# A change to a kernel

A Trainium2 kernel in Tile. Each change is traced through the code before it is run; then its result is given, and at the end why.

## The inputs

From the reference program:

~~~python
kernel_name = 'mk_conv_seq_d2_conv_nhwc512_17ea09'
~~~

The reference program's inputs, by name, type and shape:

~~~text
x: float32 [8, 32, 32, 512]
L0_conv_gn_scale: float32 [512]
L0_conv_gn_bias: float32 [512]
L0_conv_w_qkv: float32 [512, 1536]
L0_conv_b_qkv: float32 [1536]
L0_conv_w_out: float32 [512, 512]
L0_conv_b_out: float32 [512]
L1_conv_ln_g: float32 [512]
L1_conv_ln_b: float32 [512]
L1_conv_wq: float32 [512, 512]
L1_conv_bq: float32 [512]
L1_conv_wv: float32 [512, 512]
L1_conv_bv: float32 [512]
L1_conv_dw_w: float32 [512, 1, 7, 7]
L1_conv_dw_b: float32 [512]
L1_conv_pw_w: float32 [2, 512, 1, 1]
L1_conv_mq_w: float32 [512, 512]
L1_conv_mq_b: float32 [512]
L1_conv_mk_w: float32 [512, 512]
L1_conv_mk_b: float32 [512]
L1_conv_mv_w: float32 [512, 512]
L1_conv_mv_b: float32 [512]
L1_conv_mo_w: float32 [512, 512]
L1_conv_mo_b: float32 [512]
L1_conv_mlp_w: float32 [512, 512]
L1_conv_mlp_b: float32 [512]
~~~

## The kernel

This version passes the check below. Lines that stand in the diff are not repeated here, as marked.

~~~python
from contextlib import ExitStack
import concourse.bass as bass
import concourse.tile as tile
from concourse import mybir
from concourse.bass import ds, ts
from concourse.masks import make_identity
from concourse._compat import with_exitstack
F32 = mybir.dt.float32
I32 = mybir.dt.int32
AF = mybir.ActivationFunctionType
ALU = mybir.AluOpType
AX = mybir.AxisListType
PSUM = bass.MemoryType.PSUM
DRAM = bass.MemoryType.DRAM
P = 128
B = 8
H = W = 32
S = H * W
C = 512
NC = C // P
NT = S // P
QB = 512
NQB = S // QB
NQT = QB // P
NH = 8
HD = 64
NHP = NH // 2
GRP = 16
G = 16
NS = G * G
KS = 7
# ... lines 32 to 118 stand in the diff
    tc: tile.TileContext,
    x: bass.AP,
    gn_scale: bass.AP,
    gn_bias: bass.AP,
    w_qkv: bass.AP,
    b_qkv: bass.AP,
    w_out: bass.AP,
    b_out: bass.AP,
    ln_g: bass.AP,
    ln_b: bass.AP,
    wq: bass.AP,
    bq: bass.AP,
    wv: bass.AP,
    bv: bass.AP,
    dw_w: bass.AP,
    dw_b: bass.AP,
    pw_w: bass.AP,
    mq_w: bass.AP,
    mq_b: bass.AP,
    mk_w: bass.AP,
    mk_b: bass.AP,
    mv_w: bass.AP,
    mv_b: bass.AP,
    mo_w: bass.AP,
    mo_b: bass.AP,
    mlp_w: bass.AP,
    mlp_b: bass.AP,
    out: bass.AP,
):
    nc = tc.nc
    x_tok = x.rearrange("b h w c -> b (h w) c")
# ... lines 150 to 162 stand in the diff
    nc.gpsimd.memset(eps_ln, 1e-5)
    mid = [dram.tile([S, C], F32, tag=f"mid{b}", name=f"mid{b}") for b in range(B)]
    def mm_tile():
        return ps_mm.tile([P, QB], F32, tag="mm", name="mm")
    def load_w(pool, w, name):
        t = pool.tile([P, NC, w.shape[1]], F32, tag=name, name=name)
        nc.sync.dma_start(t, w.rearrange("(c p) o -> p c o", p=P))
        return t
    def load_cols(pool, v, name):
        t = pool.tile([P, v.shape[0] // P], F32, tag=name, name=name)
        with nc.allow_non_contiguous_dma(reason="a vector onto partitions"):
            nc.sync.dma_start(t, v.rearrange("(c p) -> p c", p=P))
        return t
    def load_row(pool, v, name):
        t = pool.tile([P, C], F32, tag=name, name=name)
        nc.sync.dma_start(t, v.partition_broadcast(P))
        return t
    def add_cols(dst, w, vec):
        n = dst.shape[1]
        ps = mm_tile()
        for o in range(n):
            for c in range(NC):
                nc.tensor.matmul(
                    ps[:, o : o + 1],
                    lhsT=w[:, c, ts(o, P)],
                    rhs=vec[:, c : c + 1],
                    start=(c == 0),
                    stop=(c == NC - 1),
                )
        nc.vector.tensor_tensor(dst, ps[:, 0:n], dst, ALU.add)
    def add_row(pool, dst, w, vec):
        rep = pool.tile([P, NC, P], F32, tag="rep", name="rep")
        nc.vector.tensor_copy(rep, vec.unsqueeze(2).to_broadcast([P, NC, P]))
        ps = mm_tile()
        for c in range(NC):
            nc.tensor.matmul(
                ps, lhsT=rep[:, c, :], rhs=w[:, c, :], start=(c == 0), stop=(c == NC - 1)
            )
        nc.vector.tensor_tensor(dst, ps, dst, ALU.add)
    def rstd(dst, var, eps):
        nc.scalar.activation(dst, var, AF.Sqrt, bias=eps)
        nc.vector.reciprocal(dst, dst)
    with ExitStack() as l0:
# ... lines 206 to 217 stand in the diff
            nc.sync.dma_start(wqkv[:, :, ts(i, C)], w_src[:, :, ts(i, C)])
        wout = load_w(wp, w_out, "wout")
        gsc = load_cols(wp, gn_scale, "gsc")
        gbi = load_cols(wp, gn_bias, "gbi")
        bqkv = load_cols(wp, b_qkv, "bqkv")
        bout = load_row(wp, b_out, "bout")
        add_cols(bqkv, wqkv, gbi)
# ... lines 225 to 230 stand in the diff
        ng = P // GRP
        nc.gpsimd.affine_select(
            out=g3, in_=g3, pattern=[[-GRP, ng], [0, GRP]], compare_op=ALU.is_ge,
            fill=0.0, base=0, channel_multiplier=1,
        )
        nc.gpsimd.affine_select(
# ... lines 237 to 319 stand in the diff
                        nc.tensor.matmul(
                            ps[:, ts(i, P)],
                            lhsT=xT[:, c, ts(t0 + i, P)],
# ... lines 323 to 373 stand in the diff
        wqq = wp.tile([P, NC, C], F32, tag="wqq", name="wqq")
        wvk = wp.tile([P, NC, C], F32, tag="wvk", name="wvk")
        wvv = wp.tile([P, NC, C], F32, tag="wvv", name="wvv")
        wo = load_w(wp, mo_w, "wo")
        wm = load_w(wp, mlp_w, "wm")
        bq_row = load_row(wp, bq, "bq_row")
        bo_row = load_row(wp, mo_b, "bo_row")
        bm_row = load_row(wp, mlp_b, "bm_row")
        lng_row = load_row(wp, ln_g, "lng_row")
        lnb_row = load_row(wp, ln_b, "lnb_row")
        bqq = load_cols(wp, mq_b, "bqq")
        bvk = load_cols(wp, mk_b, "bvk")
        bvv = load_cols(wp, mv_b, "bvv")
        dwb = load_cols(wp, dw_b, "dwb")
        dww = wp.tile([P, NC, KS * KS], F32, tag="dww", name="dww")
        nc.sync.dma_start(dww, dw_w.rearrange("(c p) a u v -> p c (a u v)", p=P))
        pww = wp.tile([P, NC, 2], F32, tag="pww", name="pww")
        with nc.allow_non_contiguous_dma(reason="a small weight onto partitions"):
            for o in range(2):
                nc.sync.dma_start(
                    pww[:, :, o], pw_w[o].rearrange("(c p) a b -> p (c a b)", p=P)
                )
        with tc.tile_pool(name="prep", bufs=1) as prep:
            wv_r = load_w(prep, wv, "wv_r")
            mq_r = load_w(prep, mq_w, "mq_r")
            mk_r = load_w(prep, mk_w, "mk_r")
            mv_r = load_w(prep, mv_w, "mv_r")
            lng = load_cols(prep, ln_g, "lng")
            lnb = load_cols(prep, ln_b, "lnb")
            bv_c = load_cols(prep, bv, "bv_c")
            add_cols(bqq, mq_r, load_cols(prep, bq, "bq_c"))
            add_cols(bvk, mk_r, bv_c)
            add_cols(bvv, mv_r, bv_c)
            add_row(prep, bo_row, wo, bvv)
            add_row(prep, bm_row, wm, lnb)
            def transposed(w, name):
                t = prep.tile([P, NC, C], F32, tag=name, name=name)
                for m in range(NC):
                    ps = mm_tile()
                    for c in range(NC):
                        nc.tensor.transpose(ps[:, ts(c, P)], w[:, c, ts(m, P)], ident)
                    nc.scalar.copy(t[:, m, :], ps)
                return t
            def product(dst, aT, b):
                for i in range(NC):
                    ps = mm_tile()
                    for m in range(NC):
                        nc.tensor.matmul(
                            ps, lhsT=aT[:, m, ts(i, P)], rhs=b[:, m, :],
                            start=(m == 0), stop=(m == NC - 1),
                        )
                    nc.scalar.copy(dst[:, i, :], ps)
            wqT = transposed(wq_r, "wqT")
            product(wqq, wqT, mq_r)
            wvT = transposed(wv_r, "wvT")
            product(wvk, wvT, mk_r)
            product(wvv, wvT, mv_r)
            for c in range(NC):
                g = lng[:, c : c + 1]
                nc.vector.tensor_scalar(wm[:, c, :], wm[:, c, :], g, None, ALU.mult)
        refs = wp.tile([P, 2, 2], F32, tag="refs", name="refs")
        pid = wp.tile([P, 1], I32, tag="pid", name="pid")
        rc = wp.tile([P, 2], I32, tag="rc", name="rc")
        nc.gpsimd.iota(pid, pattern=[[0, 1]], base=0, channel_multiplier=1)
        nc.vector.tensor_scalar(rc[:, 0:1], pid, 4, None, ALU.logical_shift_right)
        nc.vector.tensor_scalar(rc[:, 1:2], pid, G - 1, None, ALU.bitwise_and)
        for h in range(2):
            nc.vector.tensor_copy(refs[:, h, :], rc)
# ... lines 442 to 460 stand in the diff
            for i in range(NT):
                stats = work.tile([P, 6], F32, tag="stats", name="stats")
                nc.vector.bn_stats(stats, t[:, i, :])
                nc.vector.bn_aggr(mv[:, i, :], stats)
            rstd(rs, mv[:, :, 1], eps_ln)
            return mv, rs
        def queried(t):
            mv, rs = moments(t)
            hat = work.tile([P, NT, C], F32, tag="hat", name="hat")
            for i in range(NT):
                nc.vector.tensor_scalar(
                    hat[:, i, :], t[:, i, :], mv[:, i, 0:1], rs[:, i : i + 1],
                    ALU.subtract, ALU.mult,
                )
                nc.gpsimd.tensor_tensor(hat[:, i, :], hat[:, i, :], lng_row, ALU.mult)
                nc.gpsimd.tensor_tensor(hat[:, i, :], hat[:, i, :], lnb_row, ALU.add)
            return hat
        def offsets(hat):
            o = work.tile([P, NC, NS], F32, tag="o", name="o", bufs=1)
            for cb in range(NC):
                for par in range(2):
                    ps = mm_tile()
                    for c in range(NC):
                        nc.tensor.matmul(
                            ps,
                            lhsT=hat[:, par * NC + c, ts(cb, P)],
                            rhs=wq_r[:, c, :],
                            start=(c == 0), stop=(c == NC - 1),
                        )
                    nc.vector.tensor_tensor(
                        pad[:, ds(3 + par * (H // 2), H // 2), ds(3, W)],
                        ps.rearrange("p (i j) -> p i j", j=W),
                        bq_row.rearrange("p (i j) -> p i j", j=W),
                        ALU.add,
                    )
                acc = o[:, cb, :].rearrange("p (i j) -> p i j", j=G)
                upper = work.tile([P, G, G], F32, tag="upper", name="upper", bufs=1)
                for u in range(KS):
                    for v in range(KS):
                        tap = dww[:, cb, u * KS + v : u * KS + v + 1]
                        src = pad[:, ds(u, G, 2), ds(v, G, 2)]
                        if u < UPPER:
                            if u == 0 and v == 0:
                                nc.scalar.activation(upper, src, AF.Copy, scale=tap)
                            else:
                                term = work.tile([P, G, G], F32, tag="term", name="term")
                                nc.scalar.activation(term, src, AF.Copy, scale=tap)
                                nc.gpsimd.tensor_tensor(upper, upper, term, ALU.add)
                        elif u == UPPER and v == 0:
                            nc.vector.tensor_scalar(acc, src, tap, None, ALU.mult)
                        else:
                            nc.vector.scalar_tensor_tensor(acc, src, tap, acc, ALU.mult, ALU.add)
                nc.vector.tensor_tensor(acc, acc, upper, ALU.add)
                nc.scalar.activation(o[:, cb, :], o[:, cb, :], AF.Gelu, bias=dwb[:, cb : cb + 1])
            ps = mm_tile()
            for h in range(2):
                for cb in range(NC):
                    nc.tensor.matmul(
                        ps[:, ts(h, 2)], lhsT=o[:, cb, ts(h, P)], rhs=pww[:, cb, :],
                        start=(cb == 0), stop=(cb == NC - 1),
                    )
            th = work.tile([P, 2, 2], F32, tag="th", name="th")
            nc.scalar.activation(th.rearrange("p h o -> p (h o)"), ps[:, 0:4], AF.Tanh)
            return th
        def sampled(b, th):
            vt = nc.vector
            def small(name, dt=F32, n=4):
                return work.tile([P, n], dt, tag=name, name=name)
            co = small("co")
            vt.tensor_tensor(co, th.rearrange("p h o -> p (h o)"), refs.rearrange("p h o -> p (h o)"), ALU.add)
            vt.tensor_scalar(co, co, 1.0, G / 2.0, ALU.add, ALU.mult)
            vt.tensor_scalar(co, co, 1.0, 0.5 * (W - 1), ALU.add, ALU.mult)
            ci = small("ci", I32)
            vt.tensor_copy(ci, co)
            cf = small("cf")
            vt.tensor_copy(cf, ci)
            up = small("up")
            vt.tensor_tensor(up, cf, co, ALU.is_gt)
            c2 = work.tile([P, 2, 4], F32, tag="c2", name="c2")
            vt.tensor_tensor(c2[:, 0, :], cf, up, ALU.subtract)
            vt.tensor_scalar(c2[:, 1, :], c2[:, 0, :], 1.0, None, ALU.add)
            w2 = work.tile([P, 2, 4], F32, tag="w2", name="w2")
            vt.tensor_tensor(w2[:, 1, :], co, c2[:, 0, :], ALU.subtract)
            vt.tensor_scalar(w2[:, 0, :], w2[:, 1, :], -1.0, 1.0, ALU.mult, ALU.add)
            cl = work.tile([P, 2, 4], F32, tag="cl", name="cl")
            vt.tensor_scalar(cl, c2, 0.0, float(W - 1), ALU.max, ALU.min)
            inside = work.tile([P, 2, 4], F32, tag="inside", name="inside")
            vt.tensor_tensor(inside, cl, c2, ALU.is_equal)
            vt.tensor_tensor(w2, w2, inside, ALU.mult)
            cl4 = cl.rearrange("p a (h o) -> p a h o", o=2)
            w4 = w2.rearrange("p a (h o) -> p a h o", o=2)
            wt = work.tile([P, 4, 2], F32, tag="wt", name="wt")
            fi = work.tile([P, 4, 2], F32, tag="fi", name="fi")
            for k in range(4):
                ax, ay = k % 2, k // 2
                vt.tensor_tensor(wt[:, k, :], w4[:, ax, :, 1], w4[:, ay, :, 0], ALU.mult)
                vt.scalar_tensor_tensor(
                    fi[:, k, :], cl4[:, ay, :, 0], float(W), cl4[:, ax, :, 1], ALU.mult, ALU.add
                )
            ii = work.tile([P, 4, 2], I32, tag="ii", name="ii")
            vt.tensor_copy(ii, fi)
            smp = work.tile([P, 2, C], F32, tag="smp", name="smp", bufs=1)
            for h in range(2):
                s = smp[:, h, :]
                for k in range(4):
                    row = tmp("row")
                    nc.gpsimd.indirect_dma_start(
                        out=row,
                        out_offset=None,
                        in_=mid[b][:, :],
                        in_offset=bass.IndirectOffsetOnAxis(ap=ii[:, k, h : h + 1], axis=0),
                    )
                    weight = wt[:, k, h : h + 1]
                    if k == 0:
                        vt.tensor_scalar(s, row, weight, None, ALU.mult)
                    else:
                        vt.scalar_tensor_tensor(s, row, weight, s, ALU.mult, ALU.add)
            return smp
        def keys_and_values(smp):
            def chunk(c, s0, n):
                return smp[:, c % 2, ds(2 * s0 + c // 2, n, 2)]
            for hp in range(NHP):
                ps = mm_tile()
                for c in range(NC):
                    nc.tensor.matmul(
# ... lines 586 to 597 stand in the diff
                    nc.tensor.matmul(
# ... lines 599 to 607 stand in the diff
            for i in range(0, NT, 2):
                nc.sync.dma_start(xt[:, i : i + 2, :], src[:, i : i + 2, :])
            hat = queried(xt)
            for t in range(NT):
                nc.gpsimd.tensor_tensor(xt[:, t, :], xt[:, t, :], bo_row, ALU.add)
            return xt, hat, sampled(b, offsets(hat))
        def back(b, xt, attT):
            for t in range(NT):
                ps = mm_tile()
                for c in range(NC):
                    nc.tensor.matmul(
                        ps, lhsT=attT[:, c, ts(t, P)], rhs=wo[:, c, :],
                        start=(c == 0), stop=(c == NC - 1),
                    )
                nc.vector.tensor_tensor(xt[:, t, :], ps, xt[:, t, :], ALU.add)
            mv, rs = moments(xt)
            for t in range(NT):
                z = tmp("z")
                nc.vector.tensor_scalar(
                    z, xt[:, t, :], mv[:, t, 0:1], rs[:, t : t + 1], ALU.subtract, ALU.mult
                )
                ps = mm_tile()
                for c in range(NC):
                    nc.tensor.transpose(ps[:, ts(c, P)], z[:, ts(c, P)], ident)
                zT = tmp("zT")
                nc.scalar.copy(zT, ps)
                ps = mm_tile()
                for c in range(NC):
                    nc.tensor.matmul(
                        ps, lhsT=zT[:, ts(c, P)], rhs=wm[:, c, :],
                        start=(c == 0), stop=(c == NC - 1),
                    )
                res = tmp("res")
                nc.vector.tensor_tensor(res, ps, bm_row, ALU.add)
                nc.scalar.activation(res, res, AF.Gelu)
                nc.gpsimd.tensor_tensor(res, res, xt[:, t, :], ALU.add)
                nc.sync.dma_start(out_tok[b, ts(t, P), :], res)
        xt, hat, smp = front(0)
        done = None
        for b in range(B):
            keys_and_values(smp)
            if done is not None:
                back(*done)
            attT = work.tile([P, NC, S], F32, tag="attT", name="attT", bufs=1)
            for hp in range(NHP):
                for half in range(2):
                    ps = mm_tile()
                    for c in range(NC):
                        nc.tensor.matmul(
# ... lines 657 to 681 stand in the diff
            done = b, xt, attT
            if b + 1 < B:
                xt, hat, smp = following
        back(*done)
_INS = [
    "x", "L0_conv_gn_scale", "L0_conv_gn_bias", "L0_conv_w_qkv", "L0_conv_b_qkv", "L0_conv_w_out",
    "L0_conv_b_out", "L1_conv_ln_g", "L1_conv_ln_b", "L1_conv_wq", "L1_conv_bq", "L1_conv_wv",
    "L1_conv_bv", "L1_conv_dw_w", "L1_conv_dw_b", "L1_conv_pw_w", "L1_conv_mq_w", "L1_conv_mq_b",
    "L1_conv_mk_w", "L1_conv_mk_b", "L1_conv_mv_w", "L1_conv_mv_b", "L1_conv_mo_w",
    "L1_conv_mo_b", "L1_conv_mlp_w", "L1_conv_mlp_b",
]
_OUTS = [((B, H, W, C), "float32")]
def kernel(**inputs):
    import numpy as _np
    import concourse.bacc as _bacc
    import concourse.tile as _tile
    from concourse import mybir as _mybir
    from concourse.bass_utils import run_bass_kernel_spmd as _run
    nc = _bacc.Bacc("TRN2", target_bir_lowering=False, num_devices=1)
    arrays, args = {}, []
    for name in _INS:
        a = _np.ascontiguousarray(inputs[name])
        arrays[f"in_{name}_dram"] = a
        args.append(nc.dram_tensor(f"in_{name}_dram", a.shape, _mybir.dt.from_np(a.dtype), kind="ExternalInput").ap())
    for i, (shape, dtype) in enumerate(_OUTS):
        dt = _mybir.dt.from_np(_np.dtype(dtype))
        args.append(nc.dram_tensor(f"out_{i}_dram", shape, dt, kind="ExternalOutput").ap())
    with _tile.TileContext(nc) as tc:
        attention_then_deformable_attention(tc, *args)
    r = _run(nc, [arrays], core_ids=[0])
    return r.results[0]["out_0_dram"]
~~~

## The check

Each version is built for the chip and then run in the instruction-level simulator with its race detector on. The run must end, and the outputs must be finite and agree with the reference within bounds. A version can fail by a data race, a semaphore race, a deadlock, NaN or inf, wrong values, a read of memory that it has not written, or a refusal by the build. The simulator fills memory that was never written with NaN and refuses most reads of bytes that still belong to an earlier tile. Tile gives a tile its slot at its first write; tiles of one tag take their slots in the order in which the code first writes them, while other ready work may be reordered; a deadlock over slots is found when the kernel is built. The race detector takes semaphore waits and drains, with what follows from them, as order. Queue order serves between TensorE's matmuls and transposes, except in the row-tile case below; on another engine it does not order a compute instruction's write after an earlier compute instruction's read, whatever the distance. It also counts as data races, when nothing orders them, two engines on one PSUM bank and 32-partition quadrant, reads included; two matmuls from different row tiles of one tiling mode into one bank and quadrant; and two Pool instructions in which different Q7 cores both read or both write the same 16 partitions, the cores being counted from each operand's start partition. A wait on an engine's compute instruction covers its earlier compute instructions. Most reads of SBUF or PSUM bytes last written under another tensor's name are refused, padding included.

## Change 1, to the kernel above

~~~diff
--- before.py
+++ after.py
@@ -32,87 +32,106 @@
 UPPER = 3
 PADW = W + 6
 PADH = H + 5
-KA = HD + NQT
 class Attention:
-    def __init__(self, nc, ident, sel, ps_mm, ps_sc, ps_av, work, scale):
-        self.nc, self.ident, self.sel, self.scale = nc, ident, sel, scale
-        self.ps_mm, self.ps_sc, self.ps_av, self.work = ps_mm, ps_sc, ps_av, work
-        self.pending = self.sums = None
-    def push(self, **unit):
-        self.shift(unit["q_aug"], unit["k_aug"], unit["nk"])
+    def __init__(self, nc, ident, ps_mm, ps_sc, ps_av, work):
+        self.nc, self.ident, self.work = nc, ident, work
+        self.ps_mm, self.ps_sc, self.ps_av = ps_mm, ps_sc, ps_av
+        self.pending = self.av = self.sums = None
+    def push(self, between=None, **u):
+        u["e"] = self.scores(u)
         self.flush()
-        self.pending = unit
+        if between is not None:
+            between()
+        u["et"] = self.transposed(u)
+        self.pending = u
     def flush(self):
         if self.pending is not None:
-            unit, self.pending = self.pending, None
-            self.attend(unit)
-            if unit["after"] is not None:
-                unit["after"]()
-    def shift(self, q_aug, k_aug, nk):
-        nc = self.nc
-        nmax = self.work.tile([P, NQT], F32, tag="nmax", name="nmax", bufs=3)
-        per = (2 * QB) // nk
-        for q0 in range(0, NQT, per):
-            sc = self.ps_sc.tile([P, 2 * QB], F32, tag="sc", name="sc")
-            for i in range(per):
-                qt = q0 + i
-                for k0 in range(0, nk, QB):
-                    n = min(QB, nk)
+            u, self.pending = self.pending, None
+            self.product(u)
+            if u["out"] is not None:
+                self.divide(u["out"], u["sums"])
+    def scores(self, u):
+        nc, n = self.nc, u["tiles"]
+        nk = 2 * QB // n
+        if u["at"] == 0:
+            self.sums = self.work.tile([P, NQT, 2], F32, tag="sums", name="sums", bufs=3)
+        u["sums"] = self.sums
+        sc = [self.ps_sc.tile([P, 2 * QB], F32, tag="sc", name="sc") for _ in range(2)]
+        for i in range(n):
+            for k0 in range(0, nk, QB):
+                w = min(QB, nk)
+                for h in range(2):
+                    rows = ds(h * HD, HD)
                     nc.tensor.matmul(
-                        sc[:, ds(i * nk + k0, n)],
-                        lhsT=q_aug[0:HD, ts(qt, P)],
-                        rhs=k_aug[0:HD, ds(k0, n)],
+                        sc[h][:, ds(i * nk + k0, w)],
+                        lhsT=u["q"][rows, ts(i, P)],
+                        rhs=u["k"][rows, ds(k0, w)],
                         start=True,
                         stop=True,
                     )
+        nmax = [self.work.tile([P, NQT], F32, tag="nmax", name="nmax", bufs=6) for _ in range(2)]
+        for h in range(2):
             nc.vector.tensor_reduce(
-                nmax[:, q0 : q0 + per],
-                sc.rearrange("p (i k) -> p i k", i=per),
-                AX.X,
-                ALU.max,
-                negate=True,
+                nmax[h][:, 0:n], sc[h].rearrange("p (i k) -> p i k", i=n), AX.X, ALU.max, negate=True
             )
-        tp = self.ps_mm.tile([P, QB], F32, tag="mm", name="tp")
-        nc.tensor.transpose(tp[0:NQT, 0:P], nmax, self.ident)
-        nc.vector.tensor_tensor(
-            q_aug[HD:KA, :].rearrange("p (i q) -> p i q", i=NQT),
-            tp[0:NQT, 0:P].unsqueeze(1).to_broadcast([NQT, NQT, P]),
-            self.sel.unsqueeze(2).to_broadcast([NQT, NQT, P]),
-            ALU.mult,
+        es = []
+        for h in range(2):
+            e = self.work.tile([P, 2 * QB], F32, tag="e", name="e", bufs=3)
+            for i in range(n):
+                nc.scalar.activation(
+                    e[:, ts(i, nk)], sc[h][:, ts(i, nk)], AF.Exp, bias=nmax[h][:, i : i + 1],
+                    accum_out=u["sums"][:, u["at"] + i, h : h + 1],
+                )
+            es.append(e)
+        return es
+    def transposed(self, u):
+        nc, n = self.nc, u["tiles"]
+        nk = 2 * QB // n
+        blocks = [(i, j) for j in range(nk // P) for i in range(n)]
+        ets = []
+        for h in range(2):
+            et = self.work.tile([P, 2 * QB], F32, tag="et", name="et", bufs=4)
+            for half in range(2):
+                ps = self.ps_mm.tile([P, QB], F32, tag="mm", name="mm")
+                for s, (i, j) in enumerate(blocks[half * 4 : half * 4 + 4]):
+                    nc.tensor.transpose(
+                        ps[:, ts(s, P)], u["e"][h][:, ds(i * nk + j * P, P)], self.ident
+                    )
+                if half == 0:
+                    nc.vector.tensor_copy(et[:, ts(half, QB)], ps)
+                else:
+                    nc.scalar.copy(et[:, ts(half, QB)], ps)
+            ets.append(et)
+        return ets
+    def product(self, u):
+        nc, n = self.nc, u["tiles"]
+        nq, nkt = n * P, 2 * QB // n // P
+        if u["at"] == 0:
+            self.av = self.ps_av.tile([P, QB], F32, tag="av", name="av")
+        for j in range(nkt):
+            for h in range(2):
+                nc.tensor.matmul(
+                    self.av[ds(h * HD, HD), ds(u["at"] * P, nq)],
+                    lhsT=u["v"](j, h),
+                    rhs=u["et"][h][:, ts(j, nq)],
+                    start=(j == 0),
+                    stop=(j == nkt - 1),
+                )
+    def divide(self, out, sums):
+        nc = self.nc
+        rs = self.work.tile([P, NQT, 2], F32, tag="rs2", name="rs2", bufs=2)
+        nc.vector.reciprocal(rs, sums)
+        rep = self.work.tile([P, QB], F32, tag="rep", name="rep", bufs=1)
+        nc.vector.tensor_copy(
+            rep.rearrange("p (n d) -> p n d", d=HD),
+            rs.rearrange("p i h -> p (i h)").unsqueeze(2).to_broadcast([P, 2 * NQT, HD]),
         )
-    def attend(self, u):
-        nc = self.nc
-        q_aug, k_aug = u["q_aug"], u["k_aug"]
-        nkt = u["nk"] // P
-        av = self.ps_av.tile([P, QB], F32, tag="av", name="av")
-        for j0 in range(0, nkt, 2):
-            sc = self.ps_sc.tile([P, 2 * QB], F32, tag="sc", name="sc")
-            for r in range(2):
-                nc.tensor.matmul(
-                    sc[:, ts(r, QB)],
-                    lhsT=k_aug[:, ts(j0 + r, P)],
-                    rhs=q_aug,
-                    start=True,
-                    stop=True,
-                )
-            e = self.work.tile([P, 2 * QB], F32, tag="e", name="e", bufs=u["e_bufs"])
-            nc.scalar.activation(e, sc, AF.Exp, scale=self.scale)
-            for r in range(2):
-                nc.tensor.matmul(
-                    av,
-                    lhsT=u["v_aug"](j0 + r),
-                    rhs=e[:, ts(r, QB)],
-                    start=(j0 + r == 0),
-                    stop=(j0 + r == nkt - 1),
-                )
-        own, ones = (ds(0, HD), ds(HD, HD)) if u["head"] == 0 else (ds(HD, HD), ds(0, HD))
-        if u["head"] == 0:
-            self.sums = self.work.tile([P, QB], F32, tag="sums", name="sums", bufs=2)
-        nc.scalar.copy(self.sums[own, :], av[ones, :])
-        nc.scalar.copy(u["out"][own, :], av[own, :])
-        if u["head"] == 1:
-            nc.vector.reciprocal(self.sums, self.sums)
-            nc.vector.tensor_tensor(u["out"], u["out"], self.sums, ALU.mult)
+        ps = self.ps_mm.tile([P, QB], F32, tag="mm", name="mm")
+        for i in range(NQT):
+            nc.tensor.transpose(ps[:, ts(i, P)], rep[:, ts(i, P)], self.ident)
+        inv = self.work.tile([P, QB], F32, tag="inv", name="inv", bufs=1)
+        nc.scalar.copy(inv, ps)
+        nc.vector.tensor_tensor(out, self.av, inv, ALU.mult)
 @with_exitstack
 def attention_then_deformable_attention(
     ctx: ExitStack,
@@ -150,13 +169,11 @@
     out_tok = out.rearrange("b h w c -> b (h w) c")
     const = ctx.enter_context(tc.tile_pool(name="const", bufs=1))
     dram = ctx.enter_context(tc.tile_pool(name="dram", bufs=1, space=DRAM))
-    ps_mm = ctx.enter_context(tc.tile_pool(name="ps_mm", bufs=2, space=PSUM))
+    ps_mm = ctx.enter_context(tc.tile_pool(name="ps_mm", bufs=3, space=PSUM))
     ps_sc = ctx.enter_context(tc.tile_pool(name="ps_sc", bufs=2, space=PSUM))
-    ps_av = ctx.enter_context(tc.tile_pool(name="ps_av", bufs=2, space=PSUM))
+    ps_av = ctx.enter_context(tc.tile_pool(name="ps_av", bufs=1, space=PSUM))
     ident = const.tile([P, P], F32, tag="ident", name="ident")
     make_identity(nc, ident)
-    sel = const.tile([NQT, NQT], F32, tag="sel", name="sel")
-    nc.vector.tensor_copy(sel, ident[0:NQT, 0:NQT])
     eps_gn = const.tile([P, 1], F32, tag="eps_gn", name="eps_gn")
     nc.gpsimd.memset(eps_gn, 1e-6)
     eps_ln = const.tile([P, 1], F32, tag="eps_ln", name="eps_ln")
@@ -206,12 +223,12 @@
         wp = l0.enter_context(tc.tile_pool(name="w0", bufs=1))
         work = l0.enter_context(tc.tile_pool(name="work0", bufs=2))
         def load_x(b):
-            t = work.tile([P, NT, C], F32, tag="x", name="x")
+            t = work.tile([P, NT, C], F32, tag="x", name="x", bufs=1)
             src = x_tok[b].rearrange("(t p) c -> p t c", p=P)
             for i in range(0, NT, 2):
                 nc.sync.dma_start(t[:, i : i + 2, :], src[:, i : i + 2, :])
             return t
-        x_first = load_x(0)
+        x_next, norm_due = {0: load_x(0)}, []
         wqkv = wp.tile([P, NC, 3 * C], F32, tag="wqkv", name="wqkv")
         w_src = w_qkv.rearrange("(c p) o -> p c o", p=P)
         for i in range(3):
@@ -225,6 +242,8 @@
         add_row(wp, bout, wout, bqkv[:, 2 * NC : 3 * NC])
         for c in range(NC):
             nc.vector.tensor_scalar(wqkv[:, c, :], wqkv[:, c, :], gsc[:, c : c + 1], None, ALU.mult)
+            nc.vector.tensor_scalar(wqkv[:, c, 0:C], wqkv[:, c, 0:C], 1.0 / HD, None, ALU.mult)
+        nc.vector.tensor_scalar(bqkv[:, 0:NC], bqkv[:, 0:NC], 1.0 / HD, None, ALU.mult)
         gmat = wp.tile([P, P], F32, tag="gmat", name="gmat")
         nc.gpsimd.memset(gmat, 1.0 / GRP)
         g3 = gmat.rearrange("p (g c) -> p g c", c=GRP)
@@ -237,83 +256,74 @@
             out=g3, in_=g3, pattern=[[GRP, ng], [0, GRP]], compare_op=ALU.is_ge,
             fill=0.0, base=GRP - 1, channel_multiplier=-1,
         )
-        vaug = [wp.tile([P, NT, 2, P], F32, tag=f"vaug{i}", name=f"vaug{i}") for i in range(2)]
-        kaug = [
-            [wp.tile([KA, S], F32, tag=f"kaug{i}{h}", name=f"kaug{i}{h}") for h in range(2)]
-            for i in range(2)
-        ]
-        for i in range(2):
-            nc.gpsimd.memset(vaug[i][:, :, 0, HD:P], 1.0)
-            nc.gpsimd.memset(vaug[i][:, :, 1, 0:HD], 1.0)
-            for h in range(2):
-                nc.gpsimd.memset(kaug[i][h][HD:KA, :], 1.0)
-        att = Attention(nc, ident, sel, ps_mm, ps_sc, ps_av, work, 1.0 / HD)
-        def normed(b, xt):
-            xT = work.tile([P, NC, S], F32, tag="xT", name="xT")
+        att = Attention(nc, ident, ps_mm, ps_sc, ps_av, work)
+        def norm_steps(b, xt, into):
+            xT = into[b] = work.tile([P, NC, S], F32, tag="xT", name="xT")
             stats = work.tile([P, NC, NQB, 6], F32, tag="stats", name="stats")
-            mv = work.tile([P, NC, 2], F32, tag="mv", name="mv")
-            for blk in range(NQB):
-                for c in range(NC):
-                    ps = mm_tile()
-                    for i in range(NQT):
-                        nc.tensor.transpose(
-                            ps[:, ts(i, P)], xt[:, blk * NQT + i, ts(c, P)], ident
-                        )
-                    if c % 2 == 0:
-                        nc.scalar.copy(xT[:, c, ts(blk, QB)], ps)
-                    else:
-                        nc.vector.tensor_copy(xT[:, c, ts(blk, QB)], ps)
-                    nc.vector.bn_stats(stats[:, c, blk, :], xT[:, c, ts(blk, QB)])
-            for c in range(NC):
-                nc.vector.bn_aggr(mv[:, c, :], stats[:, c, :, :].rearrange("p s f -> p (s f)"))
-            ps = mm_tile()
-            nc.tensor.matmul(ps[:, 0:NC], lhsT=gmat, rhs=mv[:, :, 0], start=True, stop=True)
-            mu = work.tile([P, NC], F32, tag="mu", name="mu")
-            nc.vector.tensor_copy(mu, ps[:, 0:NC])
-            dev = work.tile([P, NC], F32, tag="dev", name="dev")
-            nc.vector.tensor_tensor(dev, mv[:, :, 0], mu, ALU.subtract)
-            nc.vector.tensor_tensor(dev, dev, dev, ALU.mult)
-            nc.vector.tensor_tensor(dev, dev, mv[:, :, 1], ALU.add)
-            ps = mm_tile()
-            nc.tensor.matmul(ps[:, 0:NC], lhsT=gmat, rhs=dev, start=True, stop=True)
-            rs = work.tile([P, NC], F32, tag="rs", name="rs")
-            rstd(rs, ps[:, 0:NC], eps_gn)
-            for c in range(NC):
-                nc.vector.tensor_scalar(
-                    xT[:, c, :], xT[:, c, :], mu[:, c : c + 1], rs[:, c : c + 1],
-                    ALU.subtract, ALU.mult,
-                )
-            for t in range(NT):
-                nc.gpsimd.tensor_tensor(xt[:, t, :], xt[:, t, :], bout, ALU.add)
-            return xT
-        def project_out(b, xt, attT):
+            def turn(blk, c):
+                ps = mm_tile()
+                for i in range(NQT):
+                    nc.tensor.transpose(ps[:, ts(i, P)], xt[:, blk * NQT + i, ts(c, P)], ident)
+                if c % 2 == 0:
+                    nc.scalar.copy(xT[:, c, ts(blk, QB)], ps)
+                else:
+                    nc.vector.tensor_copy(xT[:, c, ts(blk, QB)], ps)
+                nc.vector.bn_stats(stats[:, c, blk, :], xT[:, c, ts(blk, QB)])
+            def norm():
+                mv = work.tile([P, NC, 2], F32, tag="mv", name="mv")
+                for c in range(NC):
+                    nc.vector.bn_aggr(mv[:, c, :], stats[:, c, :, :].rearrange("p s f -> p (s f)"))
+                ps = mm_tile()
+                nc.tensor.matmul(ps[:, 0:NC], lhsT=gmat, rhs=mv[:, :, 0], start=True, stop=True)
+                mu = work.tile([P, NC], F32, tag="mu", name="mu")
+                nc.vector.tensor_copy(mu, ps[:, 0:NC])
+                dev = work.tile([P, NC], F32, tag="dev", name="dev")
+                nc.vector.tensor_tensor(dev, mv[:, :, 0], mu, ALU.subtract)
+                nc.vector.tensor_tensor(dev, dev, dev, ALU.mult)
+                nc.vector.tensor_tensor(dev, dev, mv[:, :, 1], ALU.add)
+                ps = mm_tile()
+                nc.tensor.matmul(ps[:, 0:NC], lhsT=gmat, rhs=dev, start=True, stop=True)
+                rs = work.tile([P, NC], F32, tag="rs", name="rs")
+                rstd(rs, ps[:, 0:NC], eps_gn)
+                for c in range(NC):
+                    nc.vector.tensor_scalar(
+                        xT[:, c, :], xT[:, c, :], mu[:, c : c + 1], rs[:, c : c + 1],
+                        ALU.subtract, ALU.mult,
+                    )
+            turns = [lambda blk=blk, c=c: turn(blk, c) for blk in range(NQB) for c in range(NC)]
+            return [*turns, norm]
+        def out_steps(b, attT):
+            src = x_tok[b].rearrange("(t p) c -> p t c", p=P)
             dst = mid[b].rearrange("(t p) c -> p t c", p=P)
-            for t in range(NT):
+            def step(t):
+                xr = work.tile([P, C], F32, tag="xr", name="xr", bufs=3)
+                nc.sync.dma_start(xr, src[:, t, :])
+                nc.gpsimd.tensor_tensor(xr, xr, bout, ALU.add)
                 ps = mm_tile()
                 for c in range(NC):
                     nc.tensor.matmul(
                         ps, lhsT=attT[:, c, ts(t, P)], rhs=wout[:, c, :],
                         start=(c == 0), stop=(c == NC - 1),
                     )
-                nc.vector.tensor_tensor(xt[:, t, :], ps, xt[:, t, :], ALU.add)
-                if t % 2 == 1:
-                    nc.sync.dma_start(dst[:, t - 1 : t + 1, :], xt[:, t - 1 : t + 1, :])
-        def keys_and_values(xT, hp):
-            ks, vs = kaug[hp % 2], vaug[hp % 2]
-            for blk in range(NQB):
+                nc.vector.tensor_tensor(xr, ps, xr, ALU.add)
+                nc.sync.dma_start(dst[:, t, :], xr)
+            return [lambda t=t: step(t) for t in range(NT)]
+        def qkv_steps(b, hp, xTs, into):
+            q = work.tile([P, S], F32, tag="q", name="q")
+            k = work.tile([P, S], F32, tag="k", name="k")
+            v = work.tile([P, NT, P], F32, tag="v", name="v")
+            into[b, hp] = q, k, v
+            def rows(dst, w0, bias, blk):
+                xT = xTs[b]
                 ps = mm_tile()
                 for c in range(NC):
                     nc.tensor.matmul(
-                        ps, lhsT=wqkv[:, c, ds(C + hp * P, P)], rhs=xT[:, c, ts(blk, QB)],
+                        ps, lhsT=wqkv[:, c, ds(w0, P)], rhs=xT[:, c, ts(blk, QB)],
                         start=(c == 0), stop=(c == NC - 1),
                     )
-                for h in range(2):
-                    rows = ds(h * HD, HD)
-                    nc.scalar.activation(
-                        ks[h][0:HD, ts(blk, QB)], ps[rows, :], AF.Identity,
-                        bias=bqkv[rows, NC + hp : NC + hp + 1],
-                    )
-            for t0 in range(0, NT, 4):
+                nc.scalar.activation(dst[:, ts(blk, QB)], ps, AF.Identity, bias=bias)
+            def values(t0):
+                xT = xTs[b]
                 ps = mm_tile()
                 for i in range(4):
                     for c in range(NC):
@@ -323,51 +333,59 @@
                             rhs=wqkv[:, c, ds(2 * C + hp * P, P)],
                             start=(c == 0), stop=(c == NC - 1),
                         )
-                p3 = ps.rearrange("p (t o) -> p t o", o=P)
-                for h in range(2):
-                    cols = ds(h * HD, HD)
-                    nc.scalar.copy(vs[:, t0 : t0 + 4, h, cols], p3[:, :, cols])
-        xt, xT = x_first, normed(0, x_first)
+                nc.vector.tensor_copy(v[:, t0 : t0 + 4, :], ps.rearrange("p (t o) -> p t o", o=P))
+            steps = []
+            for blk in range(NQB):
+                steps.append(lambda blk=blk: rows(k, C + hp * P, bqkv[:, NC + hp : NC + hp + 1], blk))
+            for blk in range(NQB):
+                steps.append(lambda blk=blk: rows(q, hp * P, bqkv[:, hp : hp + 1], blk))
+            return steps + [lambda t0=t0: values(t0) for t0 in range(0, NT, 4)]
+        xTs, qkv = {}, {}
+        for step in norm_steps(0, x_next.pop(0), xTs):
+            step()
+        for step in qkv_steps(0, 0, xTs, qkv):
+            step()
+        attT_last = None
         for b in range(B):
-            attT = work.tile([P, NC, S], F32, tag="attT", name="attT", bufs=1)
+            attT = work.tile([P, NC, S], F32, tag="attT", name="attT")
+            more = b + 1 < B
             for hp in range(NHP):
-                keys_and_values(xT, hp)
-                if hp == 1 and b + 1 < B:
-                    xt_next = load_x(b + 1)
-                for blk in range(NQB):
-                    ps = mm_tile()
-                    for c in range(NC):
-                        nc.tensor.matmul(
-                            ps, lhsT=wqkv[:, c, ts(hp, P)], rhs=xT[:, c, ts(blk, QB)],
-                            start=(c == 0), stop=(c == NC - 1),
-                        )
-                    q_aug = []
-                    for h in range(2):
-                        rows = ds(h * HD, HD)
-                        qa = work.tile([KA, QB], F32, tag="q_aug", name="q_aug", bufs=4)
-                        nc.vector.tensor_scalar(
-                            qa[0:HD, :], ps[rows, :], bqkv[rows, hp : hp + 1], None, ALU.add
-                        )
-                        q_aug.append(qa)
-                    for h in range(2):
-                        last = hp == NHP - 1 and blk == NQB - 1 and h == 1
-                        att.push(
-                            q_aug=q_aug[h],
-                            k_aug=kaug[hp % 2][h],
-                            v_aug=lambda j, hp=hp, h=h: vaug[hp % 2][:, j, h, :],
-                            nk=S,
-                            head=h,
-                            out=attT[:, hp, ts(blk, QB)],
-                            e_bufs=3,
-                            after=(lambda b=b, xt=xt, attT=attT: project_out(b, xt, attT))
-                            if last
-                            else None,
-                        )
-                if hp == NHP - 2 and b + 1 < B:
-                    xT_next = normed(b + 1, xt_next)
-            if b + 1 < B:
-                xt, xT = xt_next, xT_next
+                due = []
+                def plan(b=b, hp=hp, due=due, last=attT_last):
+                    if hp < 2 and last is not None:
+                        due.extend(out_steps(b - 1, last)[hp * 4 : hp * 4 + 4])
+                    if hp + 1 < NHP:
+                        due.extend(qkv_steps(b, hp + 1, xTs, qkv))
+                    if hp == 1 and b + 1 < B:
+                        x_next[b + 1] = load_x(b + 1)
+                    if hp == 2 and b + 1 < B:
+                        norm_due.extend(norm_steps(b + 1, x_next.pop(b + 1), xTs))
+                        due.extend(norm_due[:-1])
+                    if hp == 3 and b + 1 < B:
+                        due.extend(norm_due[-1:] + qkv_steps(b + 1, 0, xTs, qkv))
+                        norm_due.clear()
+                def between(qt, plan=plan, due=due):
+                    if qt == 0:
+                        plan()
+                    lo, hi = (len(due) * (qt + i) // NT for i in range(2))
+                    for step in due[lo:hi]:
+                        step()
+                q, k, v = qkv.pop((b, hp))
+                for qt in range(NT):
+                    att.push(
+                        between=lambda qt=qt, between=between: between(qt),
+                        tiles=1,
+                        at=qt % NQT,
+                        q=q[:, ts(qt, P)],
+                        k=k,
+                        v=lambda j, h, v=v: v[:, j, ds(h * HD, HD)],
+                        out=attT[:, hp, ts(qt // NQT, QB)] if qt % NQT == NQT - 1 else None,
+                    )
+            xTs.pop(b)
+            attT_last = attT
         att.flush()
+        for step in out_steps(B - 1, attT_last):
+            step()
     with ExitStack() as l1:
         wp = l1.enter_context(tc.tile_pool(name="w1", bufs=1))
         wq_r = load_w(wp, wq, "wq_r")
@@ -442,19 +460,14 @@
         nc.vector.tensor_scalar(refs[:, 1, 0:1], refs[:, 1, 0:1], float(P // G), None, ALU.add)
         nc.vector.tensor_scalar(refs, refs, 0.5, 2.0 / G, ALU.add, ALU.mult)
         nc.vector.tensor_scalar(refs, refs, -1.0, None, ALU.add)
-        vaug = wp.tile([P, 2, NH, P], F32, tag="vaug", name="vaug")
-        kaug = wp.tile([KA, NH, NS], F32, tag="kaug", name="kaug")
-        v4 = vaug.rearrange("p t (a e) o -> p t a e o", e=2)
-        for t in range(2):
-            nc.gpsimd.memset(v4[:, t, :, 0, HD:P], 1.0)
-            nc.gpsimd.memset(v4[:, t, :, 1, 0:HD], 1.0)
-        nc.gpsimd.memset(kaug[HD:KA, :, :], 1.0)
+        vals = wp.tile([P, 2, C], F32, tag="vals", name="vals")
+        keys = wp.tile([P, NHP, NS], F32, tag="keys", name="keys")
         pad = wp.tile([P, PADH, PADW], F32, tag="pad", name="pad")
         nc.gpsimd.memset(pad, 0.0)
         work = l1.enter_context(tc.tile_pool(name="work1", bufs=2))
-        att = Attention(nc, ident, sel, ps_mm, ps_sc, ps_av, work, 1.0)
+        att = Attention(nc, ident, ps_mm, ps_sc, ps_av, work)
         def tmp(name):
-            return work.tile([P, C], F32, tag="tmp", name=name, bufs=7)
+            return work.tile([P, C], F32, tag="tmp", name=name, bufs=3)
         def moments(t):
             mv = work.tile([P, NT, 2], F32, tag="mv", name="mv")
             rs = work.tile([P, NT], F32, tag="rs", name="rs")
@@ -586,12 +599,9 @@
                         ps[:, 0:NS], lhsT=wvk[:, c, ts(hp, P)], rhs=chunk(c, 0, NS),
                         start=(c == 0), stop=(c == NC - 1),
                     )
-                for h in range(2):
-                    rows = ds(h * HD, HD)
-                    nc.scalar.activation(
-                        kaug[0:HD, 2 * hp + h, :], ps[rows, 0:NS], AF.Identity,
-                        bias=bvk[rows, hp : hp + 1],
-                    )
+                nc.scalar.activation(
+                    keys[:, hp, :], ps[:, 0:NS], AF.Identity, bias=bvk[:, hp : hp + 1]
+                )
             for t in range(2):
                 ps = mm_tile()
                 for c in range(NC):
@@ -599,9 +609,7 @@
                         ps, lhsT=chunk(c, t * P, P), rhs=wvv[:, c, :],
                         start=(c == 0), stop=(c == NC - 1),
                     )
-                p4 = ps.rearrange("p (a e o) -> p a e o", e=2, o=HD)
-                for e in range(2):
-                    nc.scalar.copy(v4[:, t, :, e, ds(e * HD, HD)], p4[:, :, e, :])
+                nc.scalar.copy(vals[:, t, :], ps)
         def front(b):
             xt = work.tile([P, NT, C], F32, tag="x", name="x1")
             src = mid[b].rearrange("(t p) c -> p t c", p=P)
@@ -657,25 +665,16 @@
                             ps, lhsT=wqq[:, c, ts(hp, P)], rhs=hat[:, half * NC + c, :],
                             start=(c == 0), stop=(c == NC - 1),
                         )
-                    q_aug = []
-                    for h in range(2):
-                        rows = ds(h * HD, HD)
-                        qa = work.tile([KA, QB], F32, tag="q_aug", name="q_aug", bufs=4)
-                        nc.scalar.activation(
-                            qa[0:HD, :], ps[rows, :], AF.Identity, bias=bqq[rows, hp : hp + 1]
-                        )
-                        q_aug.append(qa)
-                    for h in range(2):
-                        att.push(
-                            q_aug=q_aug[h],
-                            k_aug=kaug[:, 2 * hp + h, :],
-                            v_aug=lambda j, hd=2 * hp + h: vaug[:, j, hd, :],
-                            nk=NS,
-                            head=h,
-                            out=attT[:, hp, ds(half, QB, 2)],
-                            e_bufs=2,
-                            after=None,
-                        )
+                    q = work.tile([P, QB], F32, tag="q", name="q")
+                    nc.scalar.activation(q, ps, AF.Identity, bias=bqq[:, hp : hp + 1])
+                    att.push(
+                        tiles=NQT,
+                        at=0,
+                        q=q,
+                        k=keys[:, hp, :],
+                        v=lambda j, h, hp=hp: vals[:, j, ds((2 * hp + h) * HD, HD)],
+                        out=attT[:, hp, ds(half, QB, 2)],
+                    )
                 if hp == 0 and b + 1 < B:
                     following = front(b + 1)
             att.flush()
~~~

### Trace

1. The hunks in order.
   - `Attention`: augmented q/k tiles and `sel` go. Now `scores`, `transposed`, `product`, `divide`, with tags sc, nmax (6), sums (3), e (3), et (4), rs2, rep, inv, mm, av.
   - Pools: `ps_mm` 3, `ps_sc` 2, `ps_av` 1.
   - Layer 0: `x` gets one buffer, `wqkv` and `bqkv` get the 1/HD factor, and work is split into step lists run by `between`.
   - The residual is reloaded as `xr`; `attT` has two buffers.
   - Layer 1: `vals` and `keys` replace `vaug` and `kaug`, `tmp` drops to 3, and the pushes use `tiles=NQT`.

2. PSUM space. mm takes 3 banks, sc takes 2 tiles of 1024 fp32 = 4 banks, av takes 1. That is 8 of 8.

3. Do the row tiles in `scores` collide? h=0 uses partitions 0:64 and h=1 uses 64:128, so they are two row tiles. They write `sc[0]` and `sc[1]`, separate two-bank tiles. Layer 0: n=1, nk=1024, w=512, k0=0 and 512, one matmul per bank. Layer 1: n=4, nk=256, two closed matmuls per bank, both of one h. If the next push gives a slot to the other h, its first matmul waits for the `Exp` reads, and those waited for the earlier matmuls. Both operands of each matmul start on the same partition, 0 or 64. The two row tiles never meet in a bank unordered.

4. Is a sc bank read by two engines at once? `tensor_reduce` reads sc[h]; `activation` on sc[h] takes `bias=nmax[h]`, so it follows. The reduce of sc[1] beside the exp of sc[0] is in other banks.

5. Index check of the transposes. Layer 0: blocks (0,0)..(0,7); half 0 holds j=0..3, half 1 holds j=4..7; `product` reads `et[:, ts(j,128)]`, nkt=8. Layer 1: blocks are (0,0),(1,0),(2,0),(3,0),(0,1)...; the source is i*256+j*128 and the destination j*512+i*128; `product` reads `ts(j,512)`, nkt=1024//4//128=2. The layouts agree. Each mm tile has a single reader engine.

6. Accumulation bits in av. For each j the code alternates h, output partitions 0:64 and 64:128 of one bank. Could the start of h=1 erase h=0's bits? The Trainium skill's PSUM page puts the zero region at bank by written quadrants, so h=0 clears quadrants 0-1 and h=1 clears 2-3. At `at`=1, j=0 clears bits over columns 0:128 too, but that group had finished and its data stay. The middle case `at`=2 and last `at`=3 are alike. The two outputs are column tiles of a full K=128 contraction, not row tiles.

7. Normalisation. The bias is -max through `negate=True`, and `accum_out` fills sums[:, at+i, h]. For layer 0 all eight values are written by qt=3; layer 1 writes all eight in one unit. `rep` column i*128+h*64+d holds 1/sum[p,i,h]; its transpose puts that at partition h*64+d, column i*128+p, exactly av's layout. The final multiply has one PSUM input, `self.av`. `self.sums` is replaced by the next unit's `scores` before the flush, yet `divide` takes `u["sums"]`, saved per unit. `self.av` changes only in `product` at `at`=0, after the former `divide`.

8. Scaling. `add_cols` and `add_row` use the raw weights first, then gsc, then 1/HD on columns 0:C and on `bqkv[:, 0:NC]`. The old code multiplied scores by 1/HD, so the values match. Layer 1 had 1.0.

9. Slots. e: two tiles per push, both read in `transposed` of that push; 3 suffice. et: two pending, read by `product` in the next push before two more are written; 4 suffice. av: last read in `divide`, before the next `at`=0 write. nmax: two per push out of 6. No cycle appears.

10. The step scheduler. b=0, hp=0: `due` has 6 qkv steps, spread over qt=0..7 by len*(qt+i)//8; the last hi is 6. hp=2: 6 qkv plus 8 turns = 14. hp=3: norm plus 6 = 7, with norm first. Is (b, hp+1) complete when popped? qt=7 ends at hi=len(due), so q, k, v are written before the next scores. `xTs[b]` is popped after hp=3, while its last user `qkv_steps(b, 3)` ran in hp=2. v(hp) is last read in the flush at hp+1, qt=0, before `between` writes v(hp+2); two buffers hold.

11. Is `attT_last` whole when `out_steps` reads it? At b=1, hp=0, qt=0 the push runs `flush()`, with the divide of (0,3,7), before `between()`. due is 4+6=10, so qt=0 runs step 0 after that divide. The final batch comes after `att.flush()`. All 8 t values are covered, 0..3 at hp=0 and 4..7 at hp=1. attT(b+1) reuses attT(b-1), whose reads ended in hp=1 of b.

12. x with one buffer: x(0) is read only by turns, all emitted before `load_x(1)` at hp=1; x(1) is turned in hp=2, and load 2 comes a whole b later. The residual no longer needs x: `xr` is loaded, gets bout, gets ps, and is stored to `mid`. All bytes of mid[b] are written before `front(b)`.

13. `tmp` with 3: row is consumed at once; z, zT, res live at most together as three, and z is freed by its transposes. No holding cycle.

14. Space, layer 0: w0 about 37376, x 16384, xT 32768, attT 32768, xr 6144, q/k/v 24576, e 12288, et 16384, rep and inv 4096: 182784 plus small tiles. Below about 208 KiB.

15. Space, layer 1, in bytes. w1: 6×8192 + 5×2048 + 784 + 4096 + 4096 + 5624 = 73992. work1: x and hat 65536, o 4096, upper 1024, term 2048, attT 16384, smp 4096, tmp 6144, q 4096, e 12288, et 16384, rep and inv 4096 = 136192. Sum 210184. With 32-byte rounding: 24 on dww and pad, ident 512, eps 64, small w1 tiles 256, small work tiles 1024, nmax/sums/rs2 352. Total 212416 against 208 KiB = 212992, leaving 576. The old layout's large tiles: w1 82184 plus work 128000, again 210184; growth is only the small tiles, 352 against 128 for nmax and sel. It fits, narrowly.

16. New names: keys (all hp, 256 columns) and vals (both t, 512 columns) are written in `keys_and_values(smp)` before the pushes. The previous b's last product is emitted by `att.flush()` first, so rewriting them is a tracked write after read. The bias slices are full [P,1].

17. Weighing: no fault was found. The riskiest new access is the pair of half-partition groups sharing the av bank, closed by the quadrant-wise zero region and by `start=(j == 0)` on disjoint quadrants. What remains is the narrow layer 1 space and the builder's treatment of fp32 column tiles. The forecast is a pass.

Verdict before the run: it passes the check (chance of passing: 87 in 100).

### Result

The version passed the check. It also gave the right result on a Trainium2 chip.

## Why change 1 passed

A near version was refused by the build:

~~~text
ValueError: Not enough space for pool "work1" with 150.34375 kb per partition, max_allocated=0 in MemoryType.SB. There was 134.75 kb per partition left
  Pool allocated at kernel.py:464
  line 707, in kernel: attention_then_deformable_attention(tc, *args)
~~~

From that version to this one (the hunks that bear on the fault; 7 others are left out):

~~~diff
--- before.py
+++ after.py
@@ -79,5 +77,5 @@
         es = []
         for h in range(2):
-            e = self.work.tile([P, 2 * QB], F32, tag="e", name="e", bufs=4)
+            e = self.work.tile([P, 2 * QB], F32, tag="e", name="e", bufs=3)
             for i in range(n):
                 nc.scalar.activation(
@@ -124,12 +122,13 @@
         rs = self.work.tile([P, NQT, 2], F32, tag="rs2", name="rs2", bufs=2)
         nc.vector.reciprocal(rs, sums)
-        rep = self.work.tile([P, NQT, 2, HD], F32, tag="rep2", name="rep2", bufs=2)
-        nc.vector.tensor_copy(rep, rs.unsqueeze(3).to_broadcast([P, NQT, 2, HD]))
+        rep = self.work.tile([P, QB], F32, tag="rep", name="rep", bufs=1)
+        nc.vector.tensor_copy(
+            rep.rearrange("p (n d) -> p n d", d=HD),
+            rs.rearrange("p i h -> p (i h)").unsqueeze(2).to_broadcast([P, 2 * NQT, HD]),
+        )
         ps = self.ps_mm.tile([P, QB], F32, tag="mm", name="mm")
         for i in range(NQT):
-            nc.tensor.transpose(
-                ps[:, ts(i, P)], rep[:, i, :, :].rearrange("p h d -> p (h d)"), self.ident
-            )
-        inv = self.work.tile([P, QB], F32, tag="inv", name="inv", bufs=2)
+            nc.tensor.transpose(ps[:, ts(i, P)], rep[:, ts(i, P)], self.ident)
+        inv = self.work.tile([P, QB], F32, tag="inv", name="inv", bufs=1)
         nc.scalar.copy(inv, ps)
         nc.vector.tensor_tensor(out, self.av, inv, ALU.mult)
@@ -465,5 +468,5 @@
         att = Attention(nc, ident, ps_mm, ps_sc, ps_av, work)
         def tmp(name):
-            return work.tile([P, C], F32, tag="tmp", name=name, bufs=7)
+            return work.tile([P, C], F32, tag="tmp", name=name, bufs=3)
         def moments(t):
             mv = work.tile([P, NT, 2], F32, tag="mv", name="mv")
~~~

The narrowest place is SBUF in the second layer. The message decides it: pool `work1` asked for 150.34375 kb per partition and 134.75 kb was left.

Four buffer counts differ between the near version and this one:
- `e`, 4 to 3: 4096 bytes.
- `rep2` to `rep`, 2 to 1: 2048 bytes.
- `inv`, 2 to 1: 2048 bytes.
- `tmp`, 7 to 3: 4 × 2048 = 8192 bytes.

Together they free 16384 bytes, 16 kb. The request becomes 134.34375 kb and fits with 0.40625 kb, 416 bytes, to spare. Restoring any one of them by a single buffer would need 2048 bytes or more and overflow; that follows by arithmetic, not run.

Three `tmp` buffers are enough because each `row` is consumed at once and `z`, `zT` and `res` need at most three slots.

The near version was refused before any instruction ran, so what its seven unprinted hunks would have done is not known.

In PSUM the two heads share the `av` bank. The code writes `self.av[ds(h * HD, HD), ...]`, and the Trainium skill's PSUM page clears written-bits by bank and written quadrant, so the heads' starts do not touch each other.

The trace in hindsight. Step 15 decided it. Its `work1` sum, 136192 + 1024 + 352 = 137568 bytes, equals 134.34375 kb exactly. Its "leaving 576" is false: the message gives 137984 − 137568 = 416. If the limit is 208 KiB, `const` and `w1` hold 75008 bytes, not the 74848 its terms add up to; the missing 160 bytes are not identified by the printed lines. The other sums recount: 182784 for layer 0, 210184 for both layouts' large tiles. The result settles both doubts left in step 17, the narrow space and the fp32 column tiles, and the chip run gave right values with them.

To carry over. When a change adds work tiles to a nearly full SBUF pool, sum tile bytes times `bufs` for every tag against what earlier pools leave, and check that each reduced `bufs` still covers the tiles live at once.
